# A change to a kernel

A Trainium2 kernel in Tile. Each change is traced through the code before it is run; then its result is given, and at the end why.

## The kernel

This version passes the check below. Lines that stand in the diff are not repeated here, as marked.

~~~python
from contextlib import ExitStack
import concourse.bass as bass
import concourse.tile as tile
from concourse import mybir
# ... lines 5 to 10 stand in the diff
AF = mybir.ActivationFunctionType
# ... lines 12 to 17 stand in the diff
EPS = 1e-05
@with_exitstack
def tile_decoder_layer(
    ctx: ExitStack,
    tc: tile.TileContext,
    x: bass.AP,
    enc: bass.AP,
    mask: bass.AP,
    Wq: bass.AP,
    bq: bass.AP,
    Wk: bass.AP,
    bk: bass.AP,
    Wv: bass.AP,
    bv: bass.AP,
    Wo: bass.AP,
    bo: bass.AP,
    W_cross: bass.AP,
    shift_weights: bass.AP,
    gate: bass.AP,
    xWq: bass.AP,
    xWk: bass.AP,
    xWv: bass.AP,
    xWo: bass.AP,
    w_gate: bass.AP,
    w_up: bass.AP,
    w_down: bass.AP,
    out: bass.AP,
):
    nc = tc.nc
    B, S, D = x.shape
    S2 = enc.shape[1]
    H = gate.shape[0]
    HD = D // H
    MS = shift_weights.shape[1]
# ... lines 52 to 65 stand in the diff
    ps = ctx.enter_context(tc.tile_pool(name="ps", bufs=2, space=PSUM))
    def pair():
        return pp.tile([P, 2, CH], F32, tag="pair", name="pair")
    def single():
# ... lines 70 to 120 stand in the diff
            nc.sync.dma_start(
                xt[:, n * QT : (n + 1) * QT, :],
                x[b, n * CH : (n + 1) * CH, :].rearrange("(t p) d -> p t d", p=P),
            )
        return xt
    x_next = load_x(0)
    stage_cm = tc.tile_pool(name="stage", bufs=1)
    stage = stage_cm.__enter__()
    def rows_in(src, n, dt, tag, eng):
        t = stage.tile([P, n, src.shape[1]], dt, tag=tag, name=tag)
        eng.dma_start(t, src.rearrange("(n p) f -> p n f", p=P))
        return t
    wq_n = rows_in(Wq, NC, F32, "wq_n", nc.sync)
    wk_n = rows_in(Wk, NC, F32, "wk_n", nc.scalar)
    wv_n = rows_in(Wv, NC, F32, "wv_n", nc.sync)
    wo_n = rows_in(Wo, NC, F32, "wo_n", nc.scalar)
    gt = stage.tile([P, NC], F32, name="gt")
# ... lines 138 to 147 stand in the diff
                gt[:, c : c + 1],
                gate[hs].unsqueeze(1).unsqueeze(2).to_broadcast([HPC, HD, 1]),
            )
            nc.sync.dma_start(
# ... lines 152 to 168 stand in the diff
            tz = stage.tile([P, HD, MS], F32, tag="tz", name="tz", bufs=2)
            nc.vector.tensor_copy(tz, sw[:, c, :].unsqueeze(1).to_broadcast([P, HD, MS]))
            nc.gpsimd.affine_select(
                out=tz, in_=tz, compare_op=ALU.is_equal, fill=0.0, base=-HD * h,
                pattern=[[-1, HD], [1, MS]], channel_multiplier=1,
            )
            nc.vector.tensor_reduce(mm[:, h, :], tz, AX.X, ALU.add)
        nc.vector.tensor_scalar(mm, mm, g1[:, c : c + 1], None, ALU.mult)
        wg_ = stage.tile([P, HD], F32, tag="wg_", name="wg_", bufs=2)
        nc.vector.tensor_scalar(wg_, wc[:, c, :], gs[:, c : c + 1], None, ALU.mult)
        nc.vector.tensor_tensor(
# ... lines 180 to 214 stand in the diff
            for i in range(n):
                nc.tensor.transpose(
# ... lines 217 to 249 stand in the diff
                nc.tensor.transpose(
                    t[:, b * S2 : (b + 1) * S2],
                    en[:, b, c * P : (c + 1) * P],
# ... lines 253 to 285 stand in the diff
        for i in range(QT):
            nc.vector.bn_stats(st[:, i, :], xt[:, n * QT + i, :])
            nc.vector.bn_aggr(mv[:, i, :], st[:, i, :])
        ve = small.tile([P, QT], F32, tag="ve", name="ve")
        nc.vector.tensor_scalar(ve, mv[:, :, 1], EPS, None, ALU.add)
        rs = small.tile([P, QT], F32, tag="rs", name="rs")
        nc.gpsimd.tensor_tensor(rs, ve, mhalf[:, :QT], ALU.pow)
        t = pair()
        for i in range(QT):
            xn = wk3.tile([P, D], F32, tag="xn", name="xn")
            nc.vector.tensor_scalar(
                xn, xt[:, n * QT + i, :], mv[:, i, 0:1], rs[:, i : i + 1],
                ALU.subtract, ALU.mult,
            )
            for c in range(NC):
# ... lines 301 to 324 stand in the diff
            for c in range(NC):
# ... lines 326 to 332 stand in the diff
            for c in range(NC):
                nc.tensor.matmul(
                    t[:, i, :], aT[:, c, i * P : (i + 1) * P], w[:, c, :],
                    start=(c == 0), stop=(c == NC - 1),
# ... lines 337 to 493 stand in the diff
                for k in range(2):
                    nc.vector.copy_predicated(
                        sc[:, k], mk[:, n * QT + i, :].unsqueeze(1).to_broadcast([P, 4, S2]),
                        neg_c.unsqueeze(2).to_broadcast([P, 4, S2]),
# ... lines 498 to 504 stand in the diff
                nc.scalar.activation(pr, pr, AF.Exp)
                t = pair().rearrange("p a (j q) -> p a j q", q=P)
# ... lines 507 to 527 stand in the diff
                    nc.tensor.matmul(
# ... lines 529 to 541 stand in the diff
        nc.vector.tensor_tensor(xs, t, xs, ALU.add)
        nc.sync.dma_start(
            out[b, n * CH : (n + 1) * CH, :].rearrange("(t p) d -> p t d", p=P), xs
        )
    for b in range(B):
        xt = x_next
        mk = xpool.tile([P, NT, S2], U8, tag="mk", name=f"mk{b}")
# ... lines 549 to 562 stand in the diff
            ffn(b, xt, n)
_INS = [
    "x", "ctx_1024", "mask_BxSxS2_bk1",
    "L0_attn_Wq", "L0_attn_bq", "L0_attn_Wk", "L0_attn_bk", "L0_attn_Wv", "L0_attn_bv",
    "L0_attn_Wo", "L0_attn_bo", "L0_attn_W_cross", "L0_attn_shift_weights", "L0_attn_gate",
    "L0_xattn_Wq", "L0_xattn_Wk", "L0_xattn_Wv", "L0_xattn_Wo",
    "L0_ffn_w_gate", "L0_ffn_w_up", "L0_ffn_w_down",
]
_OUT = ((4, 1024, 256), "float32")
def kernel(**inputs):
    import numpy as _np
    import concourse.bacc as _bacc
    import concourse.tile as _tile
    from concourse import mybir as _mybir
    from concourse.bass_utils import run_bass_kernel_spmd as _run
    nc = _bacc.Bacc("TRN2", target_bir_lowering=False, num_devices=1)
    arrays, args = {}, []
    for name in _INS:
        a = _np.ascontiguousarray(inputs[name])
        arrays[f"in_{name}_dram"] = a
        args.append(nc.dram_tensor(f"in_{name}_dram", a.shape, _mybir.dt.from_np(a.dtype), kind="ExternalInput").ap())
    shape, dtype = _OUT
    args.append(nc.dram_tensor("out_dram", shape, _mybir.dt.from_np(_np.dtype(dtype)), kind="ExternalOutput").ap())
    with _tile.TileContext(nc) as tc:
        tile_decoder_layer(tc, *args)
    r = _run(nc, [arrays], core_ids=[0])
    return r.results[0]["out_dram"]
~~~

## The check

Each version is built for the chip and then run in the instruction-level simulator with its race detector on. The run must end, and the outputs must be finite and agree with the reference within bounds. A version can fail by a data race, a semaphore race, a deadlock, NaN or inf, wrong values, a read of memory that it has not written, or a refusal by the build. The simulator fills memory that was never written with NaN and refuses most reads of bytes that still belong to an earlier tile. Tile gives a tile its slot at its first write; tiles of one tag take their slots in the order in which the code first writes them, while other ready work may be reordered; a deadlock over slots is found when the kernel is built.

## Change 1, to the kernel above

~~~diff
--- before.py
+++ after.py
@@ -5,6 +5,7 @@
 from concourse.masks import make_identity
 from concourse._compat import with_exitstack
 F32 = mybir.dt.float32
+F32R = mybir.dt.float32r
 BF16 = mybir.dt.bfloat16
 I32 = mybir.dt.int32
 U8 = mybir.dt.uint8
@@ -12,6 +13,7 @@
 ALU = mybir.AluOpType
 AX = mybir.AxisListType
 PSUM = bass.MemoryType.PSUM
+ENG = mybir.EngineType
 P = 128
 CAUSAL = -1.0e30
 NEG = -1000000000.0
@@ -52,14 +54,17 @@
     HID = w_gate.shape[0]
     NC = D // P
     NG = H // 4
+    NHP = H // 2
     NT = S // P
     CH = 512
     NQ = S // CH
     QT = CH // P
     NH = HID // P
     HPC = P // HD
+    NA = HPC // 2
     SCALE = HD ** (-0.5)
     W = 32
+    V1 = HD + 1
     SB = B * S2
     const = ctx.enter_context(tc.tile_pool(name="const", bufs=1))
     pp = ctx.enter_context(tc.tile_pool(name="pp", bufs=3, space=PSUM))
@@ -70,51 +75,75 @@
         return ps.tile([P, CH], F32, tag="single", name="single")
     ident = const.tile([P, P], F32, name="ident")
     make_identity(nc, ident)
-    ident_b = const.tile([P, P], BF16, name="ident_b")
-    nc.vector.tensor_copy(ident_b, ident)
-    mask_qk = const.tile([P, P], BF16, name="mask_qk")
-    mask_kq = const.tile([P, P], BF16, name="mask_kq")
-    for m, cm, st in ((mask_qk, 1, -1), (mask_kq, -1, 1)):
-        nc.gpsimd.memset(m, 0.0)
-        nc.gpsimd.affine_select(
-            out=m, in_=m, compare_op=ALU.is_ge, fill=CAUSAL, base=0,
-            pattern=[[st, P]], channel_multiplier=cm,
-        )
+    perm = const.tile([P, P], F32, name="perm")
+    nc.vector.tensor_copy(
+        perm.rearrange("p (j f a) -> p j f a", j=2, f=HD),
+        ident.rearrange("p (a j f) -> p j f a", j=2, f=HD),
+    )
+    id2 = const.tile([P, 2, P], BF16, name="id2")
+    cm2 = const.tile([P, 2, P], BF16, name="cm2")
+    for half in range(2):
+        for r in range(2):
+            rows = slice(64 * r, 64 * r + 64)
+            nc.gpsimd.memset(id2[rows, half], 1.0)
+            nc.gpsimd.affine_select(
+                out=id2[rows, half], in_=id2[rows, half], compare_op=ALU.is_equal,
+                fill=0.0, base=64 * half, pattern=[[-1, P]], channel_multiplier=1,
+            )
+            nc.gpsimd.memset(cm2[rows, half], 0.0)
+            nc.gpsimd.affine_select(
+                out=cm2[rows, half], in_=cm2[rows, half], compare_op=ALU.is_ge,
+                fill=CAUSAL, base=64 * half, pattern=[[-1, P]], channel_multiplier=1,
+            )
     neg_c = const.tile([P, 1], F32, name="neg_c")
     nc.vector.memset(neg_c, NEG)
     mhalf = const.tile([P, NT], F32, name="mhalf")
     nc.vector.memset(mhalf, -0.5)
-    NMP = 2
-    mpads = []
-    for i in range(NMP):
-        m = const.tile([P, QT, P], F32, name=f"mpad{i}")
-        nc.gpsimd.memset(m, 0.0)
-        mpads.append(m)
+    blk = const.tile([P, HPC], F32, name="blk")
+    nc.gpsimd.memset(blk, 1.0)
+    for sgn, base in ((1, 0), (-1, HD - 1)):
+        nc.gpsimd.affine_select(
+            out=blk, in_=blk, compare_op=ALU.is_ge, fill=0.0, base=base,
+            pattern=[[-HD * sgn, HPC]], channel_multiplier=sgn,
+        )
+    mpad = const.tile([P, QT, P], F32, name="mpad")
+    nc.gpsimd.memset(mpad, 0.0)
+    odd = const.tile([P, 1], F32, name="odd")
+    nc.gpsimd.memset(odd, 0.0)
+    sel_f = const.tile([P, 2, P], F32, name="sel_f")
+    nc.gpsimd.memset(sel_f, 0.0)
+    for p in range(2):
+        for j in range(2):
+            for d, v in ((0, 1.0), (1, -1.0)):
+                nc.gpsimd.affine_select(
+                    out=sel_f[:, p], in_=sel_f[:, p], compare_op=ALU.not_equal, fill=v,
+                    base=-(64 * j + 2 * p + d), pattern=[[0, P]], channel_multiplier=1,
+                )
+            nc.gpsimd.affine_select(
+                out=odd, in_=odd, compare_op=ALU.not_equal, fill=1.0,
+                base=-(64 * j + 2 * p + 1), pattern=[[0, 1]], channel_multiplier=1,
+            )
+    sel = const.tile([P, 2, P], F32R, name="sel")
+    nc.vector.tensor_copy(sel, sel_f)
     bo_b = const.tile([P, D], F32, name="bo_b")
     nc.scalar.dma_start(bo_b, bo.partition_broadcast(P))
     bv_b = const.tile([P, D], F32, name="bv_b")
     nc.scalar.dma_start(bv_b, bv.partition_broadcast(P))
-    bqp = const.tile([P, NG], F32, name="bqp")
-    bkp = const.tile([P, NG], F32, name="bkp")
-    wqT = const.tile([P, NC, NG * P], F32, name="wqT")
-    wkT = const.tile([P, NC, NG * P], F32, name="wkT")
+    bqp = const.tile([P, NC], F32, name="bqp")
+    bkp = const.tile([P, NC], F32, name="bkp")
+    wqT = const.tile([P, NC, D], F32, name="wqT")
+    wkT = const.tile([P, NC, D], F32, name="wkT")
     wvT = const.tile([P, NC, D], F32, name="wvT")
     woT = const.tile([P, NC, D], F32, name="woT")
-    xwq = const.tile([P, NC, NG * P], F32, name="xwq")
+    xwq = const.tile([P, NC, D], F32, name="xwq")
     xwo = const.tile([P, NC, D], F32, name="xwo")
-    k2T = const.tile([P, NG, SB], F32, name="k2T")
-    k2d = const.tile([P, NG, 4, S2], F32, name="k2d")
-    nc.gpsimd.memset(k2d, 0.0)
-    v2 = const.tile([S2, B, H, W], F32, name="v2")
+    k2T = const.tile([P, NC, SB], F32, name="k2T")
+    k2d = const.tile([P, NC, HPC, S2], F32, name="k2d")
+    v2 = const.tile([S2, B, H * V1 + W - V1], F32, name="v2")
     wgT = const.tile([P, NC, HID], F32, name="wgT")
     wuT = const.tile([P, NC, HID], F32, name="wuT")
     wdT = const.tile([P, NH, D], F32, name="wdT")
     xpool = ctx.enter_context(tc.tile_pool(name="xpool", bufs=2))
-    big = ctx.enter_context(tc.tile_pool(name="big", bufs=1))
-    qpool = ctx.enter_context(tc.tile_pool(name="qpool", bufs=2))
-    wk2 = ctx.enter_context(tc.tile_pool(name="wk2", bufs=2))
-    wk3 = ctx.enter_context(tc.tile_pool(name="wk3", bufs=3))
-    small = ctx.enter_context(tc.tile_pool(name="small", bufs=4))
     def load_x(b):
         xt = xpool.tile([P, NT, D], F32, tag="x", name=f"x{b}")
         for n in range(NQ):
@@ -138,10 +167,11 @@
     sw = stage.tile([P, NC, MS], F32, name="sw")
     wc = stage.tile([P, NC, HD], F32, name="wc")
     bqn = stage.tile([P, NC], F32, name="bqn")
-    nc.vector.memset(bkp, 1.0)
+    bkn = stage.tile([P, NC], F32, name="bkn")
     nc.scalar.dma_start(wc, W_cross.rearrange("(c h) f g -> (h f) c g", c=NC))
     with nc.allow_non_contiguous_dma(reason="small vectors, once"):
         nc.scalar.dma_start(bqn, bq.rearrange("(c p) -> p c", p=P))
+        nc.sync.dma_start(bkn, bk.rearrange("(c p) -> p c", p=P))
         for c in range(NC):
             hs = slice(c * HPC, (c + 1) * HPC)
             nc.scalar.dma_start(
@@ -152,17 +182,11 @@
                 sw[:, c, :],
                 shift_weights[hs].unsqueeze(1).to_broadcast([HPC, HD, MS]),
             )
-        for j in range(4):
-            nc.sync.dma_start(
-                bkp[W * j : W * j + HD, :],
-                bk.rearrange("(g j f) -> j f g", j=4, f=HD)[j],
-            )
     gs = stage.tile([P, NC], F32, name="gs")
     nc.scalar.activation(gs, gt, AF.Sigmoid)
     g1 = stage.tile([P, NC], F32, name="g1")
     nc.vector.tensor_scalar(g1, gs, -1.0, 1.0, ALU.mult, ALU.add)
-    bd = stage.tile([P, NC, HPC, W], F32, name="bd")
-    nc.vector.memset(bd, 0.0)
+    bd = stage.tile([P, NC, P], F32, name="bd")
     for c in range(NC):
         mm = stage.tile([P, HPC, HD], F32, tag="mm", name="mm", bufs=2)
         for h in range(HPC):
@@ -180,35 +204,32 @@
             mm, mm, wg_.unsqueeze(1).to_broadcast([P, HPC, HD]), ALU.add
         )
         nc.vector.tensor_scalar(mm, mm, SCALE, None, ALU.mult)
-        nc.gpsimd.affine_select(
-            out=mm, in_=mm, compare_op=ALU.is_ge, fill=0.0, base=0,
-            pattern=[[-HD, HPC], [0, HD]], channel_multiplier=1,
+        nc.vector.tensor_tensor(
+            mm, mm, blk.unsqueeze(2).to_broadcast([P, HPC, HD]), ALU.mult
         )
-        nc.gpsimd.affine_select(
-            out=mm, in_=mm, compare_op=ALU.is_ge, fill=0.0, base=HD - 1,
-            pattern=[[HD, HPC], [0, HD]], channel_multiplier=-1,
+        nc.vector.tensor_copy(
+            bd[:, c, :].rearrange("p (j f a) -> p j f a", j=2, f=HD),
+            mm.rearrange("p (a j) f -> p j f a", j=2),
         )
-        nc.vector.tensor_copy(bd[:, c, :, 0:HD], mm)
-    bdf = bd.rearrange("p c h w -> p c (h w)")
-    HW = HPC * W
     for ec in range(NC):
         t = single()
         for c in range(NC):
             nc.tensor.matmul(
-                t[:, c * HW : (c + 1) * HW],
+                t[:, c * P : (c + 1) * P],
                 wq_n[:, c, ec * P : (ec + 1) * P],
-                bdf[:, c, :],
+                bd[:, c, :],
                 start=True, stop=True,
             )
-        nc.vector.tensor_copy(wqT[:, ec, :], t)
+        nc.vector.tensor_copy(wqT[:, ec, :], t[:, :D])
     t = single()
-    for g in range(NG):
-        c, o = divmod(g * P, HW)
+    for c in range(NC):
         nc.tensor.matmul(
-            t[:, g : g + 1], bdf[:, c, o : o + P], bqn[:, c : c + 1],
-            start=True, stop=True,
+            t[:, c : c + 1], bd[:, c, :], bqn[:, c : c + 1], start=True, stop=True
         )
-    nc.vector.tensor_copy(bqp, t[:, 0:NG])
+    nc.vector.tensor_copy(bqp, t[:, :NC])
+    t = single()
+    nc.tensor.matmul(t[:, :NC], perm, bkn, start=True, stop=True)
+    nc.vector.tensor_copy(bkp, t[:, :NC])
     def transposed(src, n, put):
         for fc in range(src.shape[2] // P):
             t = pair().rearrange("p a b -> p (a b)")
@@ -217,33 +238,36 @@
                     t[:, i * P : (i + 1) * P], src[:, i, fc * P : (fc + 1) * P], ident
                 )
             put(fc, t[:, : n * P])
-    nc.vector.memset(wkT, 0.0)
-    transposed(
-        wk_n, NC,
-        lambda fc, t: nc.vector.tensor_copy(
-            wkT[:, fc, :].rearrange("p (h w) -> p h w", w=W)[:, :, 0:HD],
-            t.rearrange("p (h w) -> p h w", w=HD),
-        ),
-    )
+    def put_k(fc, t):
+        for c in range(NC):
+            nc.vector.tensor_copy(
+                wkT[:, fc, c * P : (c + 1) * P].rearrange("p (j f a) -> p j f a", j=2, f=HD),
+                t[:, c * P : (c + 1) * P].rearrange("p (a j f) -> p j f a", j=2, f=HD),
+            )
+    transposed(wk_n, NC, put_k)
     transposed(wv_n, NC, lambda fc, t: nc.vector.tensor_copy(wvT[:, fc, :], t))
     transposed(wo_n, NC, lambda fc, t: nc.vector.tensor_copy(woT[:, fc, :], t))
     stage_cm.__exit__(None, None, None)
-    def late_weights(late):
-        raw = late.tile([P, 3, NC, D], F32, tag="raw", name="raw")
-        for k, w in enumerate((xWq, xWk, xWv)):
-            nc.sync.dma_start(raw[:, k], w.rearrange("(n p) f -> p n f", p=P))
+    qk = ctx.enter_context(tc.tile_pool(name="qk", bufs=2))
+    w4 = ctx.enter_context(tc.tile_pool(name="w4", bufs=4))
+    wes = ctx.enter_context(tc.tile_pool(name="wes", bufs=5))
+    wk2 = ctx.enter_context(tc.tile_pool(name="wk2", bufs=2))
+    wk3 = ctx.enter_context(tc.tile_pool(name="wk3", bufs=3))
+    small = ctx.enter_context(tc.tile_pool(name="small", bufs=4))
+    def wide(shape, name, dt=F32):
+        return w4.tile(shape, dt, tag="w4", name=name)
+    def late_weights():
+        raw = []
+        for k, w in enumerate((xWk, xWv)):
+            r = wide([P, NC, D], "raw")
+            nc.sync.dma_start(r, w.rearrange("(n p) f -> p n f", p=P))
+            raw.append(r)
+        nc.sync.dma_start(xwq, xWq.rearrange("(n p) f -> p n f", p=P))
         nc.sync.dma_start(xwo, xWo.rearrange("(n p) f -> p n f", p=P))
-        en = wk2.tile([P, QT, D], F32, tag="nat", name="en")[:S2, :B, :]
+        en = wes.tile([P, 2, CH], F32, tag="es", name="en").rearrange("p a b -> p (a b)")
+        en = en.rearrange("p (b d) -> p b d", d=D)[:S2, :B, :]
         nc.sync.dma_start(en, enc.rearrange("b s d -> s b d"))
-        xwk = late.tile([P, NC, NG * P], F32, tag="raw", name="xwk")
-        for dst, k in ((xwq, 0), (xwk, 1)):
-            nc.gpsimd.memset(dst, 0.0)
-            for c in range(NC):
-                nc.gpsimd.tensor_copy(
-                    dst[:, c, :].rearrange("p (h w) -> p h w", w=W)[:, :, 0:HD],
-                    raw[:, k, c, :].rearrange("p (h w) -> p h w", w=HD),
-                )
-        enT = wk2.tile([P, NC, CH], F32, tag="aT", name="enT")[:, :, :SB]
+        enT = wes.tile([P, 2, CH], F32, tag="es", name="enT")[:, :, :SB]
         for c in range(NC):
             t = single()
             for b in range(B):
@@ -253,33 +277,42 @@
                     ident[:S2, :S2],
                 )
             nc.vector.tensor_copy(enT[:, c, :], t[:, :SB])
-        for g in range(NG):
+        for k in range(NC):
             t = single()
             for c in range(NC):
                 nc.tensor.matmul(
-                    t[:, :SB], xwk[:, c, g * P : (g + 1) * P], enT[:, c, :],
+                    t[:, :SB], raw[0][:, c, k * P : (k + 1) * P], enT[:, c, :],
                     start=(c == 0), stop=(c == NC - 1),
                 )
-            nc.vector.tensor_copy(k2T[:, g, :], t[:, :SB])
+            nc.vector.tensor_copy(k2T[:, k, :], t[:, :SB])
         nc.gpsimd.memset(v2, 1.0)
         for b in range(B):
             t = single()
             for c in range(NC):
                 nc.tensor.matmul(
-                    t[:S2, :D], enT[:, c, b * S2 : (b + 1) * S2], raw[:, 2, c, :],
+                    t[:S2, :D], enT[:, c, b * S2 : (b + 1) * S2], raw[1][:, c, :],
                     start=(c == 0), stop=(c == NC - 1),
                 )
             nc.vector.tensor_copy(
-                v2[:, b, :, 0:HD], t[:S2, :D].rearrange("p (h w) -> p h w", w=HD)
-            )
-        for w, wT, n in ((w_gate, wgT, NH), (w_up, wuT, NH), (w_down, wdT, NC)):
-            wi = late.tile([P, n, w.shape[1]], I32, tag="raw", name="wi")
-            nc.sync.dma_start(wi, w.rearrange("(n p) f -> p n f", p=P))
-            wf = late.tile([P, n, w.shape[1]], F32, tag="raw", name="wf")
-            nc.vector.tensor_scalar(wf, wi, 1.0 / 127.0, None, ALU.mult)
-            transposed(
-                wf, n, lambda fc, t, wT=wT: nc.vector.tensor_copy(wT[:, fc, :], t)
-            )
+                v2[:, b, : H * V1].rearrange("p (h w) -> p h w", w=V1)[:, :, 0:HD],
+                t[:S2, :D].rearrange("p (h w) -> p h w", w=HD),
+            )
+        for w, wT in ((w_gate, wgT), (w_up, wuT), (w_down, wdT)):
+            n_all, f = w.shape[0] // P, w.shape[1]
+            step = max(1, 1024 // f)
+            for n0 in range(0, n_all, step):
+                n = min(step, n_all - n0)
+                rows = w[n0 * P : (n0 + n) * P, :].rearrange("(n p) f -> p n f", p=P)
+                wi = wide([P, n, f], "wi", I32)
+                nc.sync.dma_start(wi, rows)
+                wf = wide([P, n, f], "wf")
+                nc.vector.tensor_scalar(wf, wi, 1.0 / 127.0, None, ALU.mult)
+                transposed(
+                    wf, n,
+                    lambda fc, t, wT=wT, n0=n0, n=n: nc.vector.tensor_copy(
+                        wT[:, fc, n0 * P : (n0 + n) * P], t
+                    ),
+                )
     def layer_norm_T(xt, n):
         st = small.tile([P, QT, nc.vector.BN_STATS_DIM], F32, tag="st", name="st")
         mv = small.tile([P, QT, nc.vector.BN_AGGR_DIM], F32, tag="mv", name="mv")
@@ -301,24 +334,30 @@
                 nc.tensor.transpose(
                     t[:, c, i * P : (i + 1) * P], xn[:, c * P : (c + 1) * P], ident
                 )
-        xnT = wk2.tile([P, NC, CH], F32, tag="xnT", name="xnT")
+        xnT = wide([P, NC, CH], "xnT")
         nc.scalar.copy(xnT, t)
         return xnT
-    def normalise(acc, nat, g):
+    def normalise(acc):
         aS = wk2.tile([P, CH], F32, tag="aS", name="aS")
         nc.vector.tensor_copy(aS, acc)
-        t = single()
-        for i in range(QT):
-            nc.tensor.transpose(t[:, i * P : (i + 1) * P], aS[:, i * P : (i + 1) * P], ident)
-        tv = t.rearrange("p (i j w) -> p i j w", j=4, w=W)
-        rd = small.tile([P, QT, 4], F32, tag="rd", name="rd")
-        nc.vector.reciprocal(rd, tv[:, :, :, HD])
-        nc.vector.tensor_tensor(
-            nat[:, :, g * 4 * HD : (g + 1) * 4 * HD].rearrange("p i (j w) -> p i j w", w=HD),
-            tv[:, :, :, 0:HD],
-            rd.unsqueeze(3).to_broadcast([P, QT, 4, HD]),
-            ALU.mult,
-        )
+        def rest(nat, g):
+            t = single()
+            for i in range(QT):
+                nc.tensor.transpose(
+                    t[:, i * P : (i + 1) * P], aS[:, i * P : (i + 1) * P], ident
+                )
+            tv = t.rearrange("p (i j w) -> p i j w", j=4, w=W)
+            rd = small.tile([P, QT, 4], F32, tag="rd", name="rd")
+            nc.vector.reciprocal(rd, tv[:, :, :, HD])
+            nc.vector.tensor_tensor(
+                nat[:, :, g * 4 * HD : (g + 1) * 4 * HD].rearrange(
+                    "p i (j w) -> p i j w", w=HD
+                ),
+                tv[:, :, :, 0:HD],
+                rd.unsqueeze(3).to_broadcast([P, QT, 4, HD]),
+                ALU.mult,
+            )
+        return rest
     def out_proj(nat, w, xt, n):
         t = pair()
         for i in range(QT):
@@ -326,7 +365,7 @@
                 nc.tensor.transpose(
                     t[:, c, i * P : (i + 1) * P], nat[:, i, c * P : (c + 1) * P], ident
                 )
-        aT = wk2.tile([P, NC, CH], F32, tag="aT", name="aT")
+        aT = wide([P, NC, CH], "aT")
         nc.scalar.copy(aT, t)
         t = pair().rearrange("p a (i d) -> p (a i) d", d=D)
         for i in range(QT):
@@ -337,157 +376,208 @@
                 )
         xs = xt[:, n * QT : (n + 1) * QT, :]
         nc.vector.tensor_tensor(xs, t, xs, ALU.add)
-    turn = [0]
-    def self_attention(xt):
-        kTs = big.tile([P, NG, S], F32, tag="kT", name="kT")
-        vs = big.tile([P, NT, H, W], F32, tag="vs", name="vs")
-        nc.gpsimd.memset(vs[:, :, :, HD:W], 1.0)
-        def project(n):
-            xnT = layer_norm_T(xt, n)
-            qT = qpool.tile([P, NG, CH], F32, tag="qT", name="qT")
-            for g in range(NG):
-                t = pair()
-                for k, w in enumerate((wqT, wkT)):
-                    for c in range(NC):
-                        nc.tensor.matmul(
-                            t[:, k, :], w[:, c, g * P : (g + 1) * P], xnT[:, c, :],
-                            start=(c == 0), stop=(c == NC - 1),
+    def spread(t, bias, order, name):
+        y = wide([P, NC, CH], "y")
+        for c in range(NC):
+            nc.scalar.activation(y[:, c, :], t[:, c, :], AF.Identity, bias=bias[:, c : c + 1])
+        hi = wk2.tile([P, NC, CH], F32R, tag="hi", name="hi", bufs=1)
+        nc.vector.tensor_copy(hi, y)
+        lo = wk2.tile([P, NC, CH], F32R, tag="lo", name="lo", bufs=1)
+        nc.gpsimd.tensor_tensor(lo, y, hi.bitcast(F32), ALU.subtract)
+        o = qk.tile([P, NHP, CH], F32R, tag=name, name=name)
+        for r, part in ((0, hi), (1, lo)):
+            for c in range(NC):
+                for k in [k for k in range(4) if order[k] == r]:
+                    for j in range(2):
+                        nc.sync.dma_start(
+                            o[64 * j + HD * k : 64 * j + HD * (k + 1), NA * c : NA * (c + 1), :].bitcast(F32),
+                            part[64 * j : 64 * (j + 1), c, :].bitcast(F32),
                         )
-                nc.scalar.activation(
-                    qT[:, g, :], t[:, 0, :], AF.Identity, bias=bqp[:, g : g + 1]
-                )
-                nc.scalar.activation(
-                    kTs[:, g, n * CH : (n + 1) * CH], t[:, 1, :],
-                    AF.Identity, bias=bkp[:, g : g + 1],
-                )
-            t = pair().rearrange("p a (i d) -> p (a i) d", d=D)
-            for i in range(QT):
+        return o
+    def project(xt, n):
+        xnT = layer_norm_T(xt, n)
+        got = []
+        for w, bias, order, name in (
+            (wqT, bqp, (0, 0, 1, 1), "q"), (wkT, bkp, (0, 1, 0, 1), "k"),
+        ):
+            t = pair()
+            for k in range(NC):
                 for c in range(NC):
                     nc.tensor.matmul(
-                        t[:, i, :], xnT[:, c, i * P : (i + 1) * P], wvT[:, c, :],
+                        t[:, k, :], w[:, c, k * P : (k + 1) * P], xnT[:, c, :],
                         start=(c == 0), stop=(c == NC - 1),
                     )
-            for i in range(QT):
-                nc.vector.tensor_tensor(
-                    vs[:, n * QT + i, :, 0:HD],
-                    t[:, i, :].rearrange("p (h w) -> p h w", w=HD),
-                    bv_b.rearrange("p (h w) -> p h w", w=HD),
-                    ALU.add,
-                )
-            xs = xt[:, n * QT : (n + 1) * QT, :]
-            nc.gpsimd.tensor_tensor(
-                xs, xs, bo_b.unsqueeze(1).to_broadcast([P, QT, D]), ALU.add
-            )
-            return qT
-        def maxima(n, g, qT):
-            mp = mpads[turn[0] % NMP]
-            turn[0] += 1
-            mpv = mp.rearrange("p i (j w) -> p i j w", w=W)[:, :, :, HD]
+            got.append(spread(t, bias, order, name))
+        vs = qk.tile([P, QT, H * V1 + W - V1], F32, tag="v", name="vs")
+        nc.gpsimd.memset(vs, 1.0)
+        t = pair().rearrange("p a (i d) -> p (a i) d", d=D)
+        for i in range(QT):
+            for c in range(NC):
+                nc.tensor.matmul(
+                    t[:, i, :], xnT[:, c, i * P : (i + 1) * P], wvT[:, c, :],
+                    start=(c == 0), stop=(c == NC - 1),
+                )
+        for i in range(QT):
+            nc.vector.tensor_tensor(
+                vs[:, i, : H * V1].rearrange("p (h w) -> p h w", w=V1)[:, :, 0:HD],
+                t[:, i, :].rearrange("p (h w) -> p h w", w=HD),
+                bv_b.rearrange("p (h w) -> p h w", w=HD),
+                ALU.add,
+            )
+        xs = xt[:, n * QT : (n + 1) * QT, :]
+        nc.gpsimd.tensor_tensor(
+            xs, xs, bo_b.unsqueeze(1).to_broadcast([P, QT, D]), ALU.add
+        )
+        return (*got, vs)
+    def self_attention(xt):
+        qkv = [project(xt, n) for n in range(NQ)]
+        steps = [(n, g) for n in range(NQ) for g in range(NG)]
+        shifts = {}
+        def maxima(n, g):
+            q = qkv[n][0]
             nk = n + 1
-            mt = None
-            if nk > 1:
-                mt = small.tile([P, QT, 4, nk], F32, tag="mt", name="mt")
+            mt = small.tile([P, QT, 2, 2, nk], F32, tag="mt", name="mt")
             for i in range(QT):
                 for kc in range(nk):
+                    k = qkv[kc][1]
                     w = CH if kc < n else (i + 1) * P
-                    for jp in range(2):
+                    for p in range(2):
+                        hp = 2 * g + p
                         t = pair()
-                        for jj in range(2):
-                            r = slice(W * (2 * jp + jj), W * (2 * jp + jj + 1))
+                        for j in range(2):
+                            r = slice(64 * j, 64 * j + 64)
                             nc.tensor.matmul(
-                                t[:, jj, :w], qT[r, g, i * P : (i + 1) * P],
-                                kTs[r, g, kc * CH : kc * CH + w],
+                                t[:, j, :w], q[r, hp, i * P : (i + 1) * P], k[r, hp, :w],
                                 start=True, stop=True,
                             )
                         if kc == n:
-                            for jj in range(2):
-                                nc.tensor.matmul(
-                                    t[:, jj, w - P : w], ident_b, mask_qk,
-                                    start=False, stop=True, skip_group_check=True,
-                                )
-                        js = slice(2 * jp, 2 * jp + 2)
-                        if nk > 1:
-                            nc.vector.tensor_reduce(mt[:, i, js, kc], t[:, :, :w], AX.X, ALU.max)
-                        else:
-                            nc.vector.tensor_reduce(
-                                mpv[:, i, js], t[:, :, :w], AX.X, ALU.max, negate=True
-                            )
-            if nk > 1:
-                nc.vector.tensor_reduce(mpv, mt, AX.X, ALU.max, negate=True)
+                            for half in range(2):
+                                for j in range(2):
+                                    r = slice(64 * j, 64 * j + 64)
+                                    nc.tensor.matmul(
+                                        t[:, j, w - P : w], id2[r, half], cm2[r, half],
+                                        start=False, stop=True, skip_group_check=True,
+                                    )
+                        nc.vector.tensor_reduce(mt[:, i, :, p, kc], t[:, :, :w], AX.X, ALU.max)
+                        yield
+            mv = mt.rearrange("q i j p k -> q (i j) p k")
+            dst = mpad.rearrange("q i (j r) -> q (i j) r", j=2)[:, :, 0:4].rearrange(
+                "q m (p d) -> q m p d", d=2
+            )
+            sh = [P, QT * 2, 2, 2]
+            if nk == 1:
+                nc.vector.tensor_copy(dst, mv[:, :, :, 0].unsqueeze(3).to_broadcast(sh))
+            else:
+                nc.vector.tensor_tensor(
+                    dst, mv[:, :, :, 0].unsqueeze(3).to_broadcast(sh),
+                    mv[:, :, :, 1].unsqueeze(3).to_broadcast(sh), ALU.max,
+                )
+            yield
             t = single()
             for i in range(QT):
-                nc.tensor.transpose(t[:, i * P : (i + 1) * P], mp[:, i, :], ident)
-            qa = wk2.tile([P, CH], F32, tag="qa", name="qa")
-            nc.vector.tensor_tensor(qa, t, qT[:, g, :], ALU.add)
-            return qa
-        def attend(n, g, qa, nat):
-            acc = single()
+                nc.tensor.transpose(t[:, i * P : (i + 1) * P], mpad[:, i, :], ident)
+            mh = wk2.tile([P, CH], F32R, tag="mh", name="mh", bufs=1)
+            nc.scalar.copy(mh, t)
+            ms = wk2.tile([P, CH], F32R, tag="ms", name="ms")
+            nc.vector.scalar_tensor_tensor(
+                ms, t, odd, mh.bitcast(F32), ALU.mult, ALU.subtract
+            )
+            shifts[n, g] = ms
+            yield
+        def all_maxima():
+            for n, g in steps:
+                yield from maxima(n, g)
+        ahead = all_maxima()
+        lag = []
+        def pull(count):
+            for _ in range(count):
+                next(ahead, None)
+        def flush(keep):
+            while len(lag) > keep:
+                lag.pop(0)()
+        def attend(n, g, nat):
+            q = qkv[n][0]
+            ms = shifts.pop((n, g))
+            acc = []
             nk = (n + 1) * QT
-            for jp in range(2):
-                for kb in range(nk):
-                    lo = max(kb - n * QT, 0) * P
+            for kb in range(nk):
+                kc, ki = divmod(kb, QT)
+                k, vs = qkv[kc][1], qkv[kc][2]
+                lo = max(kb - n * QT, 0) * P
+                for p in range(2):
+                    hp = 2 * g + p
                     t = pair()
-                    for jj in range(2):
-                        r = slice(W * (2 * jp + jj), W * (2 * jp + jj + 1))
+                    for j in range(2):
+                        r = slice(64 * j, 64 * j + 64)
                         nc.tensor.matmul(
-                            t[:, jj, lo:], kTs[r, g, kb * P : (kb + 1) * P], qa[r, lo:],
-                            start=True, stop=True,
+                            t[:, j, lo:], k[r, hp, ki * P : (ki + 1) * P], q[r, hp, lo:],
+                            start=True, stop=False,
                         )
+                    for j in range(2):
+                        r = slice(64 * j, 64 * j + 64)
+                        nc.tensor.matmul(
+                            t[:, j, lo:], sel[r, p, :], ms[r, lo:], start=False, stop=True
+                        )
+                    es = wes.tile([P, 2, CH], F32, tag="es", name="es")
+                    nc.scalar.activation(es[:, :, lo:], t[:, :, lo:], AF.Exp)
                     if kb >= n * QT:
-                        for jj in range(2):
+                        nc.gpsimd.affine_select(
+                            out=es[:, :, lo : lo + P], in_=es[:, :, lo : lo + P],
+                            compare_op=ALU.is_ge, fill=0.0, base=0,
+                            pattern=[[0, 2], [1, P]], channel_multiplier=-1,
+                        )
+                    pull(1)
+                    def weigh(p=p, kb=kb, ki=ki, lo=lo, es=es, vs=vs):
+                        if not acc:
+                            acc.append(single())
+                        for j in range(2):
+                            h = 4 * g + 2 * p + j
+                            jj = 2 * p + j
                             nc.tensor.matmul(
-                                t[:, jj, lo : lo + P], ident_b, mask_kq,
-                                start=False, stop=True, skip_group_check=True,
+                                acc[0][W * jj : W * (jj + 1), lo:],
+                                vs[:, ki, V1 * h : V1 * h + W], es[:, j, lo:],
+                                start=(kb == 0), stop=(kb == nk - 1),
                             )
-                    es = wk3.tile([P, 2, CH], F32, tag="es", name="es")
-                    nc.scalar.activation(es[:, :, lo:], t[:, :, lo:], AF.Exp)
-                    for jj in range(2):
-                        j = 2 * jp + jj
-                        nc.tensor.matmul(
-                            acc[W * j : W * (j + 1), lo:], vs[:, kb, 4 * g + j, :],
-                            es[:, jj, lo:],
-                            start=(kb == 0), stop=(kb == nk - 1),
-                        )
-            normalise(acc, nat, g)
-        steps = [(n, g) for n in range(NQ) for g in range(NG)]
-        qT = project(0)
-        qa = maxima(0, 0, qT)
+                    lag.append(weigh)
+                    flush(2)
+            rest = []
+            lag.append(lambda: rest.append(normalise(acc[0])))
+            pull(2)
+            lag.append(lambda: None)
+            lag.append(lambda: rest[0](nat, g))
+        pull(2 * 4 + 2)
         nat = None
-        for k, (n, g) in enumerate(steps):
-            ahead = None
-            if k + 1 < len(steps):
-                if steps[k + 1][1] == 0:
-                    qT = project(n + 1)
-                ahead = maxima(*steps[k + 1], qT)
+        for n, g in steps:
             if g == 0:
-                nat = wk2.tile([P, QT, D], F32, tag="nat", name="nat")
-            attend(n, g, qa, nat)
+                nat = wide([P, QT, D], "nat")
+            while (n, g) not in shifts:
+                pull(1)
+            attend(n, g, nat)
             if g == NG - 1:
-                out_proj(nat, woT, xt, n)
-            qa = ahead
+                lag.append(lambda nat=nat, n=n: out_proj(nat, woT, xt, n))
+        flush(0)
     def cross_attention(b, xt, mk, n):
         xnT = layer_norm_T(xt, n)
-        q2 = qpool.tile([P, NG, CH], F32, tag="qT", name="q2")
+        q2 = wide([P, NC, CH], "q2")
+        t = pair()
+        for k in range(NC):
+            for c in range(NC):
+                nc.tensor.matmul(
+                    t[:, k, :], xwq[:, c, k * P : (k + 1) * P], xnT[:, c, :],
+                    start=(c == 0), stop=(c == NC - 1),
+                )
+        nc.scalar.activation(q2, t, AF.Copy, scale=SCALE)
+        nat = wide([P, QT, D], "nat")
         for gp in range(NG // 2):
-            t = pair()
-            for k in range(2):
-                g = 2 * gp + k
-                for c in range(NC):
-                    nc.tensor.matmul(
-                        t[:, k, :], xwq[:, c, g * P : (g + 1) * P], xnT[:, c, :],
-                        start=(c == 0), stop=(c == NC - 1),
-                    )
-            nc.scalar.activation(q2[:, 2 * gp : 2 * gp + 2, :], t, AF.Copy, scale=SCALE)
-        nat = wk2.tile([P, QT, D], F32, tag="nat", name="nat")
-        for gp in range(NG // 2):
-            pT = late.tile([S2, 2, 4, CH], F32, tag="hp", name="pT")
+            pT = [
+                wes.tile([P, 2, CH], F32, tag="es", name="pT")[:S2] for _ in range(4)
+            ]
             for i in range(QT):
                 t = pair()
                 for k in range(2):
-                    g = 2 * gp + k
                     nc.tensor.matmul(
-                        t[:, k, : 4 * S2], q2[:, g, i * P : (i + 1) * P],
-                        k2d[:, g].rearrange("p j k -> p (j k)"),
+                        t[:, k, : 4 * S2], q2[:, gp, i * P : (i + 1) * P],
+                        k2d[:, gp, 4 * k : 4 * k + 4].rearrange("p j k -> p (j k)"),
                         start=True, stop=True,
                     )
                 sc = t[:, :, : 4 * S2].rearrange("p k (j s) -> p k j s", s=S2)
@@ -498,7 +588,7 @@
                     )
                 mx = small.tile([P, 2, 4], F32, tag="mx", name="mx")
                 nc.vector.tensor_reduce(mx, sc, AX.X, ALU.max)
-                pr = wk3.tile([P, 2, 4, S2], F32, tag="pr", name="pr")
+                pr = wk2.tile([P, 2, 4, S2], F32, tag="pr", name="pr")
                 nc.vector.tensor_tensor(
                     pr, sc, mx.unsqueeze(3).to_broadcast([P, 2, 4, S2]), ALU.subtract
                 )
@@ -507,21 +597,30 @@
                 for k in range(2):
                     for j in range(4):
                         nc.tensor.transpose(t[:S2, k, j, :], pr[:, k, j, :], ident)
-                nc.scalar.copy(pT[:, :, :, i * P : (i + 1) * P], t[:S2])
+                for k in range(2):
+                    for jp in range(2):
+                        nc.scalar.copy(
+                            pT[2 * k + jp][:, :, i * P : (i + 1) * P],
+                            t[:S2, k, 2 * jp : 2 * jp + 2, :],
+                        )
             for k in range(2):
                 g = 2 * gp + k
                 acc = single()
                 for j in range(4):
+                    h = 4 * g + j
                     nc.tensor.matmul(
-                        acc[W * j : W * (j + 1), :], v2[:, b, 4 * g + j, :], pT[:, k, j, :],
+                        acc[W * j : W * (j + 1), :], v2[:, b, V1 * h : V1 * h + W],
+                        pT[2 * k + j // 2][:, j % 2, :],
                         start=True, stop=True,
                     )
-                normalise(acc, nat, g)
+                normalise(acc)(nat, g)
         out_proj(nat, xwo, xt, n)
     def ffn(b, xt, n):
         xnT = layer_norm_T(xt, n)
-        hT = late.tile([P, NH, CH], F32, tag="hp", name="hT")
+        hT = []
         for hc in range(NH):
+            if hc % 2 == 0:
+                hT.append(wes.tile([P, 2, CH], F32, tag="es", name="hT"))
             t = pair()
             for k, w in enumerate((wgT, wuT)):
                 for c in range(NC):
@@ -529,13 +628,14 @@
                         t[:, k, :], w[:, c, hc * P : (hc + 1) * P], xnT[:, c, :],
                         start=(c == 0), stop=(c == NC - 1),
                     )
-            nc.scalar.activation(hT[:, hc, :], t[:, 0, :], AF.Silu)
-            nc.vector.tensor_tensor(hT[:, hc, :], hT[:, hc, :], t[:, 1, :], ALU.mult)
+            h = hT[hc // 2][:, hc % 2, :]
+            nc.scalar.activation(h, t[:, 0, :], AF.Silu)
+            nc.vector.tensor_tensor(h, h, t[:, 1, :], ALU.mult)
         t = pair().rearrange("p a (i d) -> p (a i) d", d=D)
         for i in range(QT):
             for hc in range(NH):
                 nc.tensor.matmul(
-                    t[:, i, :], hT[:, hc, i * P : (i + 1) * P], wdT[:, hc, :],
+                    t[:, i, :], hT[hc // 2][:, hc % 2, i * P : (i + 1) * P], wdT[:, hc, :],
                     start=(hc == 0), stop=(hc == NH - 1),
                 )
         xs = xt[:, n * QT : (n + 1) * QT, :]
@@ -549,14 +649,15 @@
         nc.sync.dma_start(mk, mask[b].rearrange("(t p) s -> p t s", p=P))
         if b + 1 < B:
             x_next = load_x(b + 1)
-        self_attention(xt)
+        with tc.manual_schedule(engines={ENG.PE}):
+            self_attention(xt)
         if b == 0:
-            with tc.tile_pool(name="raw", bufs=2) as raw:
-                late_weights(raw)
-            late = ctx.enter_context(tc.tile_pool(name="late", bufs=1))
-        for j in range(4):
-            r = slice(W * j, W * (j + 1))
-            nc.gpsimd.tensor_copy(k2d[r, :, j, :], k2T[r, :, b * S2 : (b + 1) * S2])
+            late_weights()
+        for c in range(NC):
+            nc.gpsimd.tensor_tensor(
+                k2d[:, c], k2T[:, c, b * S2 : (b + 1) * S2].unsqueeze(1).to_broadcast([P, HPC, S2]),
+                blk.unsqueeze(2).to_broadcast([P, HPC, S2]), ALU.mult,
+            )
         for n in range(NQ):
             cross_attention(b, xt, mk, n)
         for n in range(NQ):
~~~

### Trace

1. Hunks in order:
- New names `F32R`, `ENG`, `NHP`, `NA`, `V1`.
- Constants: `perm`, `id2`, `cm2`, `blk`, one `mpad`, `odd`, `sel`; unpadded weights; `v2` at stride 17.
- `bkn` load, permuted `bd`, `bqp`/`bkp` by matmul, `put_k`.
- Pools `qk`(2), `w4`(4), `wes`(5), opened after `stage` closes; `late_weights` moved onto them.
- `normalise` split in two.
- `spread` (hi/lo split, DMA), `project`, generator `maxima`, lagged `attend`.
- Cross attention, `ffn`, manual PE order, `k2d` built with `blk`.

2. Sizes. D=256, NC=2, NQ=2, QT=4. The passing code copied a whole 512-column `single` into `wqT[:, ec, :]`, so NC·HPC·32=512. That gives HPC=8, HD=16, H=16, NG=4, NHP=8, NA=4, V1=17. S2 and HID are not printed.

3. Does the permutation agree everywhere? `perm`, `bd` and `put_k` all send column a·32+j·16+f to j·64+f·4+a. `matmul(t[:, :NC], perm, bkn)` gives `bkp` the same order. `blk` keeps p−16h≥0 and 15−p+16h≥0, the two tests removed from `mm`. The dropped `memset(bd)` is covered, since `bd[:, c, :]` is written over all 128 columns.

4. `spread`. Source `part[64j:64j+64, c, :]` has row f·4+a; destination `o[64j+16k:+16, 4c:4c+4, :]` takes (f, a) in the same linear order. Loops r, c, k, j cover 128 partitions × 8 columns, 16 DMAs per tile. Head = 8c+2a+j = 2hp+j, which matches `h = 4 * g + 2 * p + j` with `hp = 2 * g + p`. Orders (hi,hi,lo,lo)·(hi,lo,hi,lo) give all four cross terms. The Trainium skill, DMA: Bandwidth & Descriptors, says a float32r destination always casts and casts need GpSimd; `.bitcast(F32)` on both sides keeps this a plain copy on the sync queue. How the builder pairs [64,512] with [16,4,512], and whether it accepts F32R matmul operands written that way, the Trainium skill does not say.

5. Causal mask in `maxima`. With the channel counted from the slice start, `id2[r, half]` selects row 64·half+p and `cm2[r, half]` holds that row's mask, so both halves together rebuild the mask. If the channel were absolute, rows 0–63 of j=1 would go unmasked. That only raises the shift, which cancels in `normalise` unless the row underflows. These matmuls accumulate onto columns just written with `start=True`.

6. Row tiles and banks. The Trainium skill, PSUM — Partial Sum Buffer, warns that two different row tiles writing one bank collide. Every score, mask and shift matmul of `maxima` and `attend` uses `r = slice(64 * j, 64 * j + 64)` with output `t[:, j, ...]`, so from them bank j sees only row tile 64j. In `weigh`, the four groups of `acc` sit in quadrants `W * jj`, and `start=(kb == 0)` clears only its own quadrant. At kb=0, lo=0, so all 512 columns are written before `aS` reads them.

7. Shift value. `dst` writes `mpad` columns 64j+2p+d = m; the rest stay zero from the memset. After the transpose, `ms = t*odd − mh` is −mh on even rows and m−mh on odd rows. `sel` weighs them +1 and −1, giving −mh−(m−mh) = −m. `mh` on ScalarE and `ms` on VectorE read one bank; `ms` takes `mh` as input and so follows it.

8. Pull counts. `maxima` yields 8+2=10 times for n=0 and 16+2=18 for n=1.
- `pull(10)` finishes (0,0).
- `attend(0,g)` pulls 8+2=10, finishing the next step at its final `pull(2)`.
- After (0,3) the `while` adds 8 pulls.
- `attend(1,g)` pulls 18; the last pulls on an exhausted generator return `None`.
At most two `ms` tiles are live against bufs=2.

9. Lag and `single` (2 slots). After an `attend`, lag is [Wa, Wb, N, None, R]. The next first trip appends W0 and pops four, so N frees `acc`. The second trip pops R (one slot, freed by VectorE), and the third pops W0, which takes the new `acc`. `maxima`'s transpose tile coexists with one `acc` only. At g=3 the extra `out_proj` entry makes R pop on the first trip, still after N. At most three `es` are live of 5. Every `pair` is released by a reader that depends only on earlier PE work, so the manual PE order closes no cycle.

10. `w4` and `wes` elsewhere. `project`: xnT and two y. Self attention: nat, aT, nat. Cross attention: xnT, q2, nat, aT, four of four. `late_weights`: two raw, wi, wf. `pT` takes 4 of 5 slots; for gp=1 they free after gp=0's matmuls, which come earlier in code. The passing code put NH·128 columns in one 1024-column pair, so NH≤8 and `hT` needs ≤4 slots. `en` as [1024]→(4,256) fits B=4.

11. Values tiles. `vs` has 16·17+15=287 columns, all set by `memset(vs, 1.0)`; h=15 reads 255:287. Column 16 of each window is the ones column that `tv[:, :, :, HD]` reads. `v2` follows the same layout. In cross attention, block 4k+j of chunk gp is head 8gp+4k+j = 4g+j, and `k2d` is fully written each batch, which replaces its memset.

12. Removed mask before Exp. The passing code added `mask_kq` before `AF.Exp`. Now `activation(es[:, :, lo:], t[:, :, lo:], AF.Exp)` runs on future keys of the diagonal block, shifted by the causal maximum only. A future score more than about 88 above that maximum gives inf in `es`. The `affine_select` with `fill=0.0` keeps only col−channel≥0 and replaces those entries before `weigh` reads them, so no inf reaches `acc`. A transient inf depends on input magnitudes that are not printed.

13. SBUF. Fixed part per partition: const about 24.8 KiB, x 16, `qk` 65536+9184 B ≈ 73, `w4` 16, `wes` 20, `wk2` 18, `wk3` 3, `small` about 2, total about 172.5 KiB. Add 24·HID+176·S2 bytes. The Trainium skill, SBUF — State Buffer, gives about 208 KiB usable. HID=1024 with S2=64 gives about 207.5 KiB; HID=512 with S2=128 about 206.5. The total cannot be formed without S2 and HID.

14. Weighing. No fault is certain from the printed lines: indices, slot counts, banks and first writes close. Three risks stay open: a build refusal over F32R operands or the reshaping DMA (step 4), space (step 13), and a data-dependent transient inf (step 12). The riskiest new access is the unmasked Exp on the diagonal block, closed for the outputs by the `affine_select` on `es[:, :, lo : lo + P]`. The forecast is a pass, with modest confidence.

Verdict before the run: it passes the check (chance of passing: 42 in 100).

### Result

The version produced NaN or inf.

~~~text
NonfiniteError: dt.float32@pair_638_set:[[1024, 128], [1, 1024]]_acted has 271 nonfinite elements, 0.206756591796875%
~~~

## Trying a fix

Step 12 found it. The message's 128×1024 set is a `pair` with `lo` = 0; 271 of 131072 is its 0.2067 percent. `_acted` fits the unmasked Exp, whose inf is refused before `affine_select` runs. The mask must precede Exp; swapping `id2` and `cm2` supplies it transposed.

~~~diff
--- before.py
+++ after.py
@@ -519,12 +519,14 @@
                             t[:, j, lo:], sel[r, p, :], ms[r, lo:], start=False, stop=True
                         )
+                    if kb >= n * QT:
+                        for half in range(2):
+                            for j in range(2):
+                                r = slice(64 * j, 64 * j + 64)
+                                nc.tensor.matmul(
+                                    t[:, j, lo : lo + P], cm2[r, half], id2[r, half],
+                                    start=False, stop=True, skip_group_check=True,
+                                )
                     es = wes.tile([P, 2, CH], F32, tag="es", name="es")
                     nc.scalar.activation(es[:, :, lo:], t[:, :, lo:], AF.Exp)
-                    if kb >= n * QT:
-                        nc.gpsimd.affine_select(
-                            out=es[:, :, lo : lo + P], in_=es[:, :, lo : lo + P],
-                            compare_op=ALU.is_ge, fill=0.0, base=0,
-                            pattern=[[0, 2], [1, P]], channel_multiplier=-1,
-                        )
                     pull(1)
                     def weigh(p=p, kb=kb, ki=ki, lo=lo, es=es, vs=vs):
~~~

Column q of `id2` picks row q of the mask, so `cm2` as the stationary operand adds `CAUSAL` where key exceeds query, and Exp gives 0 there. `maxima` already uses these operands and flags; bank j still meets only row tile 64j. No tile or slot is added. Allowed scores stay at or below about 0. The risk left is a second fault, such as wrong values, that the first one hid. Chance of passing: 85 in 100.

The patched version passed the check.

The pass bears out the cause: with `CAUSAL` added first, Exp yields 0 on future keys, so the overflow is cured at its source. The pass does not show how a chip, where the patched version was not run, treats a transient inf. "The mask must precede Exp" is too strong: capping masked scores before it, with the `affine_select` kept after it, should also do, though that was not run. Given up is the masking on GpSimd; four TensorE matmuls per diagonal tile take its place, where the kernel before the change had two.

## Why change 1 failed

The rule comes from the message: a nonfinite activation result stops the run, even where a later instruction overwrites it. Before the change, the `mask_kq` matmul bounded these entries ahead of the same Exp; the shift covers allowed keys only.

By the code, `fill=0.0` replaces exactly those entries before `weigh` reads them, so likely only the checker objects; this was not run on a chip.

The trace in hindsight. Step 12 named the transient inf, then settled for "so no inf reaches `acc`". Step 14 listed the transient inf among its open risks, yet repeated this as "closed for the outputs by the `affine_select`" and forecast a pass.

It leaned without checking on the idea that only the outputs must be finite. The check lists "NaN or inf" as a failure without limiting it to the outputs, and a select after the Exp cannot close that. No printed line bounds a future score against the causal maximum.

Step 5 held: the patched version uses the same two operands, swapped. The F32R, DMA and space risks did not stop the build, and the patched version leaves those lines alone.

To carry over. When a change moves a mask from before an Exp to after it while the shift is still the maximum over allowed keys only, check the Exp's own result on the masked entries. A later overwrite does not close a check that rejects nonfinite intermediates.
